# A change to a kernel

A Trainium2 kernel in raw Bass. Each change is traced through the code before it is run; then its result is given, and at the end why.

## The inputs

From the reference program:

~~~python
kernel_name = 'mk_seq_postln_d2_jaxref_r8_9afc93'
~~~

The reference program's inputs, by name, type and shape:

~~~text
L0_attn_hidden_states: float32 [4, 512, 256]
L0_attn_w_qkv: float32 [256, 768]
L0_attn_b_qkv: float32 [768]
L0_attn_w_out: float32 [256, 256]
L0_attn_b_out: float32 [256]
L0_ffn_amp_w: float32 [256, 256]
L0_ffn_amp_b: float32 [256]
L0_ffn_ph_w: float32 [256, 256]
L0_ffn_ph_b: float32 [256]
L0_ffn_ent_w: float32 [2, 256, 1024]
L0_ffn_ent_b: float32 [2, 1024]
L0_ffn_ent_pw: float32 [2, 1024, 256]
L0_ffn_ent_pb: float32 [2, 256]
L0_ffn_path_w: float32 [2, 2, 256, 256]
L0_ffn_path_b: float32 [2, 2, 256]
L0_ffn_phase: float32 [2, 2, 256]
L0_ffn_ln3_g: float32 [2, 256]
L0_ffn_ln3_b: float32 [2, 256]
L0_ffn_ln4_g: float32 [2, 256]
L0_ffn_ln4_b: float32 [2, 256]
L1_attn_cos: float32 [512, 16]
L1_attn_sin: float32 [512, 16]
L1_attn_Wq: float32 [256, 256]
L1_attn_Wk: float32 [256, 256]
L1_attn_Wv: float32 [256, 256]
L1_attn_Wo: float32 [256, 256]
L1_ffn_W1: float32 [6, 1024, 256]
L1_ffn_B1: float32 [6, 1024]
L1_ffn_W2: float32 [6, 256, 1024]
L1_ffn_B2: float32 [6, 256]
L1_ffn_LN_G: float32 [5, 256]
L1_ffn_LN_B: float32 [5, 256]
~~~

## The kernel

This version passes the check below. Parts that the changes do not touch are left out, as marked.

~~~python
from contextlib import ExitStack
import numpy as np
import concourse.bass as bass
from concourse import mybir
ALU = mybir.AluOpType
ACT = mybir.ActivationFunctionType
F32 = mybir.dt.float32
F32R = mybir.dt.float32r
I32 = mybir.dt.int32
P = 128
B, S, D = 4, 512, 256
RT = S // P
KC = D // P
NT = B * RT
H, DH = 16, 16
PAIRS = H // 2
SLOT = 64
# ... lines 18 to 35 left out
class Chain:
    def __init__(self, eng, sem):
        self.eng, self.sem, self.n = eng, sem, 0
    def step(self, instruction):
        instruction.then_inc(self.sem, 1)
        self.n += 1
    def settle(self):
        self.eng.wait_ge(self.sem, self.n)
# ... lines 44 to 52 left out
        ins = v.bn_stats(stats[:, k, :], tiles[k])
# ... lines 54 to 57 left out
        ins = v.bn_aggr(mv[:, k, :], stats[:, k, :])
# ... lines 59 to 90 left out
    def step(ins):
        chain.step(ins)
        chain.settle()
# ... lines 94 to 105 left out
def layernorm_steps(v, chain, w, r, xn, done, free=None):
# ... lines 107 to 112 left out
        ins = v.tensor_scalar(xn[:, k, :], r[:, k, :], w["mv"][:, k, 0:1], y[:, k:k + 1],
                              ALU.subtract, ALU.mult)
    ins.then_inc(done, 1)
def layernorm(*args):
    for _ in layernorm_steps(*args):
# ... lines 118 to 120 left out
def sb(stack, nc, name, shape, dt=F32):
    return stack.enter_context(nc.sbuf_tensor(name, shape, dt))
# ... lines 123 to 127 left out
def sems(stack, nc, names, of=""):
    return {n: stack.enter_context(nc.semaphore(of + n)) for n in names.split()}
def build(nc, A, out):
    g = Shared()
    top = ExitStack()
    with top:
        g.ps = top.enter_context(nc.psum_tensor("ps", [P, 8, 512], F32))
        g.ident = sb(top, nc, "ident", [P, P])
        g.ident_r = sb(top, nc, "ident_r", [P, P], F32R)
# ... lines 137 to 149 left out
        g.pre = sems(top, nc, "w1_in w2_in rows_in")
# ... lines 151 to 162 left out
        g.wave = sems(top, nc, "a_trig v_h a_hh v_gated g_zero v_c p_lin v_mv g_scale g_chain a_norm p_T a_th v_tl a_l1 v_l1 v_chain "
                      "v_scale", "wave_")
        g.second = sems(top, nc, "blocks_in g_ones p_unit a_exp a_v v_unit p_kv v_bd p_num v_att v_z p_attT a_atth v_attl "
                        "p_proj v_sum g_xa x3_out0 x3_out1 p_T a_xh v_xl a_w1 v_w1", "second_")
        g.feed = sems(top, nc, "p_T a_T v_T a_w v_w p_hid a_g v_gl p_out v_sum v_norm g_mul g_res g_bb "
# ... lines 168 to 179 left out
        g.heads = place(top, nc, "heads", 10 * D + 16)
# ... lines 181 to 184 left out
        g.small = place(top, nc, "small", 20 * D - 16)
        g.last_b = put(nc, "last_b", g.small, 20 * D - 16 - D, [D])
        attention0(nc, A, g, top)
        rest(nc, A, g, out)
# ... lines 189 to 212 left out
def work_table(when):
    table = {}
    for p, r, kind, arg in WORK_AT:
        if kind in PREVIOUS:
            used = when != "first"
# ... lines 218 to 221 left out
    for p, r, kind, arg in {"first": FIRST_AT, "loop": (), "last": LAST_AT}[when]:
        table[p, r] = (kind, arg)
    return dict(sorted(table.items()))
def group_at(p, r, when):
    return r == RT - 1 and p % 2 == 0 and (p > 0 or when != "first")
# ... lines 227 to 238 left out
class Uses:
    def __init__(self, before, per_entry, after):
        self.before, self.after = before, after
        self.lists = {when: per_entry(when) for when in ("first", "loop", "last")}
    def number(self, i, when, key):
        if when == "before":
            return self.before.index(key) + 1
        if when == "first":
            return len(self.before) + self.lists["first"].index(key) + 1
        start = len(self.before) + len(self.lists["first"])
# ... lines 249 to 253 left out
def attention0(nc, A, g, top):
    ps, ident, ident_r, xn = g.ps, g.ident, g.ident_r, g.xn
    x_in, x_res = g.hs[:, 0, :, :], g.hs[:, 1, :, :]
    GROUPS = H // 4
    UH = H // 2
    UC = 3 * D // 2
# ... lines 260 to 266 stand in the diff
             "v_bias v_matrix a_split v_split a_gate_h v_gate_l p_gate a_gate p_tail v_tail a_c")
    wqkv_h = put(nc, "wqkv_h", g.early, 0, [KC, 3 * D], F32R)
    wqkv_l = put(nc, "wqkv_l", g.early, 6 * D, [KC, 3 * D], F32R)
    x_h = put(nc, "x_h", g.early, 12 * D, [KC, S], F32R)
    x_l = put(nc, "x_l", g.early, 16 * D, [KC, S], F32R)
# ... lines 272 to 274 left out
    val = put(nc, "val", g.vals, 0, [RT, H, 2 * DH])
# ... lines 276 to 278 left out
    qkv = put(nc, "qkv", g.heads, 0, [RT, UC])
    q_stack = put(nc, "q_stack", g.heads, 6 * D, [UH, SLOT], F32R)
    k_stack = put(nc, "k_stack", g.heads, 8 * D, [UH, SLOT], F32R)
    heads_T = g.heads_T
    wout_h = put(nc, "wout_h", g.small, 0, [KC, D], F32R)
    wout_l = put(nc, "wout_l", g.small, 512, [KC, D], F32R)
# ... lines 285 to 289 left out
    wave_phase = put(nc, "wave_phase", g.small, 2720, [4, 4 * D // P])
# ... lines 291 to 298 left out
    neg_max = put(nc, "neg_max", g.small, 3392, [P], F32R)
# ... lines 300 to 304 left out
    stacks = ((q_stack, k_stack),
              (spare[:, 0:UH * SLOT].rearrange("p (h n) -> p h n", n=SLOT),
               spare[:, UH * SLOT:2 * UH * SLOT].rearrange("p (h n) -> p h n", n=SLOT)))
    first_banks = ((0, 1), (2, 3), (4, 5), (2, 3))
    flat = probs[:, :, :, :].rearrange("p a b c -> p (a b c)")
    raw_qkv = flat[:, 0:KC * 3 * D].rearrange("p (c n) -> p c n", c=KC)
    raw_out = flat[:, KC * 3 * D:KC * 4 * D].rearrange("p (c n) -> p c n", c=KC)
    x_dram = A["L0_attn_hidden_states"].rearrange("b (t p) d -> p b t d", p=P)
    work, outputs, exchange = ps[:, 5, :], ps[:, 6, :], ps[:, 7, :]
    block = g.block = top.enter_context(nc.Block())
    def tile_number(i, half, t):
        return RT * (2 * i + half) + t
    def entries(eng, entry):
        entry(0, "first")
# ... lines 319 to 324 left out
        at = SG_COL + (st - 1) * KC + c
        return g.bias_col[:, at:at + 1]
    HEADS_DONE = WORK.number(B - 2, "loop", ("project", (3, RT - 1))) if B > 2 else 0
    def wait(eng, sem, count):
        if not isinstance(count, int) or count > 0:
# ... lines 330 to 342 stand in the diff
        sp.dma_start(x_res, x_dram[:, 0, :, :]).then_inc(s["xres_in"], 16)
        sp.dma_start(g.w2_raw[:, :, :], A["L0_ffn_ent_w_T"][0].rearrange("(c p) n -> p c n", p=P)
                     ).then_inc(g.pre["w2_in"], 16)
        sp.dma_start(g.w1_raw[:, :, :].rearrange("p c (m d) -> p (c m) d", d=D),
                       A["L0_ffn_ent_pw"][0].rearrange("(c p) n -> p c n", p=P)).then_inc(g.pre["w1_in"], 16)
        for name, at, n in (("L0_ffn_amp_b", 0, 2), ("L0_ffn_ph_b", 2, 2)):
            sp.dma_start(bias_rows[at:at + n, :],
                         A[name].rearrange("(c p) -> c p", p=P)).then_inc(s["small_in"], 16)
        for name, at, n in (("L0_ffn_ent_b", 4, 2 * MC0), ("L1_ffn_B1", 20, BLOCKS * FC),
                            ("L1_ffn_LN_G", G_COL, (BLOCKS - 1) * KC), ("L1_ffn_LN_B", B_COL, (BLOCKS - 1) * KC)):
            sp.dma_start(bias_rows[at:at + n, :],
                         A[name].rearrange("l (c p) -> (l c) p", p=P)).then_inc(s["small_in"], 16)
        for st in range(STAGES - 1):
            name = ("L0_ffn_ln3", "L0_ffn_ln4")[st % 2]
            for which, at in (("_g", SG_COL), ("_b", SB_COL)):
                sp.dma_start(bias_rows[at + st * KC:at + (st + 1) * KC, :],
                             A[name + which][st // 2].rearrange("(c p) -> c p", p=P)).then_inc(s["small_in"], 16)
        sp.wait_ge(s["v_mod"], 1)
        sp.dma_start(mod_dram.rearrange("(p k) -> p k", p=P), wave_phase[:, 1, :]).then_inc(s["mod_out"], 16)
# ... lines 362 to 364 left out
        sp.dma_start(g.stage_c[:, :, :], A["L0_ffn_path_b"].rearrange("l w d -> (l w) d").unsqueeze(0)
                     .broadcast_to([P, 4, D])).then_inc(s["wave_rows_in"], 16)
        sp.dma_start(ent_pb, A["L0_ffn_ent_pb"].unsqueeze(0).broadcast_to([P, 2, D])).then_inc(s["wave_rows_in"], 16)
        sp.dma_start(g.last_b, A["L0_ffn_ln4_b"][1:2, :].broadcast_to([P, D])).then_inc(s["last_in"], 16)
        def max_row(i, when, pair):
            sp.wait_ge(s["ex_read"], EXCHANGE.number(i, when, ("neg", pair)) + 1)
            p = pair % PAIRS
            for o in range(2):
                row = o * SLOT + 3 * DH
# ... lines 374 to 376 left out
        def entry(i, when):
            if when != "last":
                sp.wait_ge(s["v_xT"], i + 1)
                sp.dma_start(x_in, x_dram[:, i + 1, :, :]).then_inc(s["x_in"], 16)
            for p in range(PAIRS):
                if p < PAIRS - 1 or when != "last":
                    max_row(i, when, p + 1)
                if p == 4 and when != "first":
                    sp.wait_ge(s["work_read"], WORK.number(i, when, ("out", 1)) + 1)
                    sp.dma_start(x_res, x_dram[:, i, :, :]).then_inc(s["xres_in"], 16)
                if p == 5 and when == "last":
                    sp.wait_ge(s["p_work"], WORK.number(i, when, ("entangle", (0, 1))))
                    for n, name in enumerate(("L1_attn_Wq", "L1_attn_Wk", "L1_attn_Wv", "L1_attn_Wo")):
                        sp.dma_start(raw_l1[:, n, :, :], A[name + "_T"].rearrange("(c p) n -> p c n", p=P)
# ... lines 391 to 394 left out
    def _(pool):
        pool.memset(val[:, :, :, DH:2 * DH], 1.0).then_inc(s["g_ones"], 1)
        pool.wait_ge(s["rope_in"], 32)
        chain = Chain(pool, s["g_chain"])
        def heads_of(t):
            return qkv[:, t, :].rearrange("p (h c d) -> p h c d", h=UH, c=3)
        def rotate(i, when, half, t):
            n = tile_number(i, half, t)
            if when == "before":
                pool.wait_ge(s["first_v"], n + 1)
# ... lines 405 to 415 left out
            chain.settle()
            pool.tensor_tensor(r, by_cos, by_sin, ALU.add).then_inc(s["g_rope"], 1)
        def values(half, t):
            u = half % 2
            pool.tensor_copy(val[:, t, u * UH:(u + 1) * UH, 0:DH], heads_of(t)[:, :, 2, :]
# ... lines 421 to 426 left out
        def stack_low(i, half, t):
            pool.wait_ge(s["a_stack"], tile_number(i, half, t) + 1)
            heads = qkv[:, t, :].rearrange("p (h c d) -> p h c d", h=UH, c=3)
            pool.tensor_tensor(q_stack[:, :, DH:2 * DH], heads[:, :, 0, :],
                            q_stack[:, :, 0:DH].bitcast(F32), ALU.subtract)
            pool.tensor_tensor(k_stack[:, :, 2 * DH:3 * DH], heads[:, :, 1, :],
                            k_stack[:, :, 0:DH].bitcast(F32), ALU.subtract).then_inc(s["stack_low"], 1)
# ... lines 434 to 441 left out
        def residual_bias(b):
            pool.wait_ge(s["xres_in"], 16 * b + 16)
            pool.tensor_tensor(x_res, x_res, bcast(b_out[:, :], 1, [P, RT, D]), ALU.add
                               ).then_inc(s["g_res"], 1)
        def entry(i, when):
            table = work_table(when)
            for p in range(PAIRS):
                for r in range(RT):
# ... lines 450 to 460 left out
                    if when != "first" and (p, r) == (PAIRS - 1, 0):
                        keep(i - 1, when == "last")
                    if when != "first" and (p, r) == (PAIRS - 1, 2):
                        residual_bias(i)
        for t in range(RT):
            rotate(-1, "before", 2, t)
            values(2, t)
# ... lines 468 to 473 stand in the diff
        keep(B - 1)
    @block.scalar
    def _(act):
# ... lines 477 to 490 stand in the diff
            if kind == "x_T":
                act.activation(x_h[:, arg, :], work, ACT.Copy).then_inc(s["a_xT"], 1)
            elif kind == "att_T":
                act.activation(att_h[:, arg, :], work, ACT.Copy).then_inc(s["a_attT"], 1)
            else:
                act.activation(g.xT_h[:, i - 1, arg, :], work, ACT.Copy).then_inc(s["a_nT"], 1)
        def stack_high(i, half, t, pair=stacks[0]):
            q_s, k_s = pair
            act.wait_ge(s["g_rope"], tile_number(i, half, t) + 1)
            heads = qkv[:, t, :].rearrange("p (h c d) -> p h c d", h=UH, c=3)
            act.activation(q_s.rearrange("p h (n d) -> p h n d", d=DH)[:, :, 0:3:2, :],
                           bcast(heads[:, :, 0, :], 2, [P, UH, 2, DH]), ACT.Copy)
            act.activation(k_s.rearrange("p h (n d) -> p h n d", d=DH)[:, :, 0:2, :],
                           bcast(heads[:, :, 1, :], 2, [P, UH, 2, DH]), ACT.Copy).then_inc(s["a_stack"], 1)
# ... lines 505 to 520 left out
        def matrix_high(st):
# ... lines 522 to 525 left out
            else:
                for c in range(KC):
                    ins = act.activation(g.stage_w_h[:, st, c, :], src[:, c, :], ACT.Copy, scale=row_gain(st, c))
# ... lines 529 to 535 left out
        raw_loads = [(raw_gate[:, :, n * D:(n + 1) * D], A[name].rearrange("(c p) n -> p c n", p=P), "gate_in")
                     for n, name in enumerate(("L0_ffn_amp_w", "L0_ffn_ph_w"))]
        raw_loads += [(raw_path[:, n, :, :], A["L0_ffn_path_w"][n // 2, n % 2].rearrange("(c p) n -> p c n", p=P),
                       "path_in") for n in range(4)]
        ent_dram = A["L0_ffn_ent_w_T"][1].rearrange("(c p) n -> p c n", p=P)
        raw_loads += [(g.xn[:, 1, :, :], ent_dram[:, 0:4, :], "ent_in"), (x_in, ent_dram[:, 4:8, :], "ent_in"),
                      (raw_pw1, A["L0_ffn_ent_pw"][1].rearrange("(c p) n -> p c n", p=P), "ent_in")]
# ... lines 543 to 546 left out
        def entry(i, when):
            table = work_table(when)
            for p in range(PAIRS):
                for r in range(RT):
# ... lines 551 to 555 left out
                    if r == 2 and p % 2 == 0 and (p or when != "first"):
# ... lines 557 to 566 left out
                        gate_weights_high()
                    if when == "last" and (p, r) in MATRIX_HIGH_AT:
                        matrix_high(MATRIX_HIGH_AT[p, r])
        def first_copies(t):
            act.wait_ge(s["first_s"], t + 1)
# ... lines 572 to 583 stand in the diff
                act.wait_ge(s["first_s"], t - 1)
            stack_high(-1, 2, t, stacks[t % 2])
            if t:
                first_copies(t - 1)
        act.wait_ge(s["out_in"], 16)
        act.activation(wout_h[:, :, :], raw_out, ACT.Copy).then_inc(s["wsplit_h"], 1)
        first_copies(RT - 1)
        stack_high(-1, 3, 0)
        act.activation(wave_phase[:, 2, 0:1], wave_phase[:, 3, 0:1], ACT.Exp)
        entries(act, entry)
        copy_outputs(B - 1, "last", GROUPS - 1, ("group", GROUPS - 2))
        for n in range(4):
            gate_function(act, g, n)
        for c in range(KC):
            act.wait_ge(s["p_tail"], c + 1)
            act.activation(att_h[:, c, :], ps[:, c, :], ACT.Copy).then_inc(s["a_attT"], 1)
        act.wait_ge(s["v_split"], STAGES)
# ... lines 601 to 613 left out
    def _(pe):
        pe.wait_ge(s["ident_in"], 16)
        def max_pass(i, p, t, unit_at):
            if p % UP == 0:
                if unit_at[1] == "before":
                    pe.wait_ge(s["first_copied"], 2 * (t + 1))
# ... lines 620 to 623 left out
            for o in range(2):
                n = (i * PAIRS + p) * 2 * RT + 2 * t + o
                rows = slice(o * SLOT, (o + 1) * SLOT)
# ... lines 627 to 629 left out
        def score_pass(i, p, r):
            j = J_ORDER[r]
            if r == 0:
                pe.wait_ge(s[f"m_row{p % 2}"], 32 * (i * (PAIRS // 2) + p // 2 + 1))
            wait(pe, s["a_exp"], ((i * PAIRS + p) * RT + r) * 2 - (0 if r == 0 else 1))
            for o in range(2):
                rows = slice(o * SLOT, (o + 1) * SLOT)
                pe.matmul(ps[:, score_bank(r, o), 0:COLS[j]], heads_T[rows, p // UP, 1, p % UP, j * P:(j + 1) * P],
                          heads_T[rows, p // UP, 0, p % UP, j * P:S], start=True, stop=True).then_inc(s["p_score"], 1)
        def value_pass(i, q, r):
# ... lines 640 to 645 left out
            for h in range(4):
                rows = 2 * DH * h
                mm = pe.matmul(outputs[rows:rows + 2 * DH, j * P:S], val[:, j, 4 * q + h, :],
# ... lines 649 to 652 left out
        def max_rows(i, when, p, pair):
            pe.wait_ge(s["v_neg"], pair + 3)
            pe.wait_ge(s["ex_read"], EXCHANGE.number(i, when, ("neg", p)))
            pe.transpose(exchange[:, 0:P].bitcast(F32R), neg_max[:, :], ident_r[:, :]).then_inc(s["p_ex"], 1)
        def transpose_outputs(i, when, q):
            pe.wait_ge(s["a_out"], i * GROUPS + q + 2)
            pe.wait_ge(s["ex_read"], EXCHANGE.number(i, when, ("group", q if when != "after" else -1)))
            for t in range(RT):
                mm = pe.transpose(exchange[:, t * P:(t + 1) * P], out_T[:, t * P:(t + 1) * P], ident[:, :])
            mm.then_inc(s["p_ex"], 1)
        def project(bank, half, t):
            u, n = half % 2, 0
            for c in range(KC):
                for x, w in ((x_h, wqkv_h), (x_h, wqkv_l), (x_l, wqkv_h)):
# ... lines 667 to 670 left out
        def turn_stack(bank, heads):
            for p in range(UP):
                mm = pe.transpose(bank[:, p * P:(p + 1) * P].bitcast(F32R),
                                  heads[:, 2 * p:2 * p + 2, :].rearrange("p a b -> p (a b)"), ident_r[:, :])
            return mm
        def project_out(bank, half):
            for t in (2 * half, 2 * half + 1):
                n = 0
                for c in range(KC):
                    for x, w in ((att_h, wout_h), (att_h, wout_l), (att_l, wout_h)):
# ... lines 681 to 684 left out
        def use_work(i, when, kind, arg):
# ... lines 686 to 693 left out
            elif kind == "bias":
                pe.wait_ge(s["small_in"], 96 + 16 * 2 * (STAGES - 1))
                mm = pe.transpose(work[:, 0:BIAS_COLS], bias_rows[:, :], ident[0:BIAS_COLS, 0:BIAS_COLS])
# ... lines 697 to 717 left out
            else:
                if kind == "x_T":
                    pe.wait_ge(s["x_in"], 16 * (i + 2))
                    src = x_in
# ... lines 722 to 727 left out
                for t in range(RT):
                    mm = pe.transpose(work[:, t * P:(t + 1) * P], src[:, t, arg * P:(arg + 1) * P], ident[:, :])
            mm.then_inc(s["p_work"], 1)
            if kind == "stack":
                pe.wait_ge(s["ex_read"], EXCHANGE.number(i, when, (kind, arg)))
                mm = turn_stack(exchange, q_stack)
# ... lines 734 to 746 stand in the diff
                        value_pass(i, p // 2 - 1, r + 2)
                    elif p == 0 and r < 2 and when != "first":
                        value_pass(i - 1, GROUPS - 1, r + 2)
                    if r == 1 and (p < PAIRS - 1 or when != "last"):
                        max_rows(i, when, p + 1, i * PAIRS + p + 1)
# ... lines 752 to 755 left out
        def first_project(half, t, bank):
            project(ps[:, bank, :], half, t).then_inc(s["first_p"], 1)
        def first_stack(t):
            pe.wait_ge(s["stack_low"], t + 1)
            for bank, heads in zip(first_banks[t], stacks[t % 2][::-1]):
                mm = turn_stack(ps[:, bank, :], heads)
            mm.then_inc(s["first_s"], 1)
        pe.wait_ge(s["x_in"], 16)
        for c in range(KC):
            for t in range(RT):
                mm = pe.transpose(ps[:, c, t * P:(t + 1) * P], x_in[:, t, c * P:(c + 1) * P], ident[:, :])
            mm.then_inc(s["first_T"], 1)
        pe.wait_ge(s["v_xT"], 1)
        pe.wait_ge(s["wsplit_l"], 1)
        for t in range(RT):
            first_project(2, t, 2 + t)
        pe.wait_ge(s["const_v"], 1)
        first_stack(0)
        pe.wait_ge(s["wsplit_l"], 2)
        first_project(3, 0, 6)
        pe.wait_ge(s["first_v"], 2)
        first_stack(1)
        first_project(3, 1, 7)
        pe.wait_ge(s["first_v"], 4)
        first_stack(2)
        max_pass(0, 0, 0, (-1, "before"))
        pe.wait_ge(s["first_copied"], 4)
        first_stack(3)
        max_pass(0, 0, 1, (-1, "before"))
        pe.wait_ge(s["first_copied"], 6)
        first_project(3, 2, 4)
        max_pass(0, 0, 2, (-1, "before"))
        first_project(3, 3, 5)
# ... lines 789 to 798 stand in the diff
            value_pass(B - 1, GROUPS - 1, r)
        def turn_tail(src, bank):
            for c in range(KC):
                for t in range(RT):
                    mm = pe.transpose(ps[:, bank + c, t * P:(t + 1) * P], src[:, t, c * P:(c + 1) * P], ident[:, :])
                mm.then_inc(s["p_tail"], 1)
# ... lines 805 to 825 left out
        gate_product(pe, g, 11)
    @block.vector
    def _(v):
        chain = Chain(v, s["v_chain"])
        for name in ("work_read", "ex_read", "a_out", "v_norm", "g_x1"):
# ... lines 831 to 836 stand in the diff
        chain.settle()
        chain.step(v.tensor_scalar(sin_full, sin_half, ROUND_MAGIC, None, ALU.subtract))
        chain.settle()
        before = phase
        for c in TWO_PI:
            chain.step(v.scalar_tensor_tensor(turn, sin_full, -c, before, ALU.mult, ALU.add))
# ... lines 843 to 859 stand in the diff
            for o in range(2):
                v.wait_ge(s["p_max"], (i * PAIRS + p) * 2 * RT + 2 * t + o + 1)
                v.tensor_tensor_reduce(
                    ps[:, o, 0:(t + 1) * P], ps[:, o, 0:(t + 1) * P], q_mask[:, S - (t + 1) * P:S],
                    1.0, MASKED, ALU.add, ALU.max,
                    top_score[:, p % 2, o * RT + t:o * RT + t + 1]).then_inc(s["v_max"], 1)
        def negate(i, p):
            v.wait_ge(s["v_max"], (i * PAIRS + p + 1) * 2 * RT + 2)
            v.tensor_scalar(neg_max[:, 0:2 * RT], top_score[:, p % 2, :], -1.0, None,
                            ALU.mult).then_inc(s["v_neg"], 1)
        def take_rows(i, when, key, pair, half):
            v.wait_ge(s["p_ex"], EXCHANGE.number(i, when, ("neg", key)))
            wait(v, s[f"m_row{pair}"], 32 * half)
            v.tensor_copy(neg_rows[:, pair, :], ps[0:2 * RT, 7, 0:P]).then_inc(s["ex_read"], 1)
        def take_outputs(i, when, q):
            v.wait_ge(s["p_ex"], EXCHANGE.number(i, when, ("group", q if when != "after" else -1)))
            o = exchange.rearrange("p (t h d) -> p t h d", t=RT, h=4)
            chain.step(v.reciprocal(inv[:, :, :], o[:, :, :, DH]))
            chain.settle()
            q = q % GROUPS
            v.tensor_tensor(
                att[:, :, 4 * q * DH:4 * (q + 1) * DH].rearrange("p t (h d) -> p t h d", h=4),
                o[:, :, :, 0:DH], bcast(inv[:, :, :], 3, [P, RT, 4, DH]), ALU.mult).then_inc(s["ex_read"], 1)
        def low(i, when, kind, c):
            b = i + 1 if kind == "x_T" else i - 1
            v.wait_ge(s[{"x_T": "a_xT", "att_T": "a_attT", "next_T": "a_nT"}[kind]], KC * b + c + 1)
            if kind == "x_T":
                high, dst = x_h[:, c, :], x_l[:, c, :]
# ... lines 888 to 891 left out
            v.tensor_tensor(dst, work, high.bitcast(F32), ALU.subtract).then_inc(s["work_read"], 1)
            if kind == "x_T" and c == KC - 1:
                v.sem_inc(s["v_xT"], 1)
        def take_work(i, when, kind, arg):
# ... lines 896 to 906 left out
            elif kind == "entangle":
                l, c = arg
                chain.settle()
# ... lines 910 to 913 left out
            elif kind == "constant":
                chain.settle()
# ... lines 916 to 918 left out
            elif kind == "offset":
                chain.settle()
# ... lines 921 to 925 left out
            else:
                v.wait_ge(s["g_res"], i)
# ... lines 928 to 930 left out
        def add_identity(n):
            for c in range(KC):
                ins = v.tensor_tensor(raw_path[:, n, c, c * P:(c + 1) * P], raw_path[:, n, c, c * P:(c + 1) * P],
                                      ident[:, :], ALU.add)
# ... lines 935 to 946 left out
        def prepare():
# ... lines 948 to 968 left out
            v.tensor_tensor(g.gate_l, raw_gate, g.gate_h.bitcast(F32), ALU.subtract).then_inc(s["v_gate_l"], 1)
# ... lines 970 to 973 left out
            chain.settle()
# ... lines 975 to 990 left out
        def entry(i, when):
# ... lines 992 to 995 left out
            for n, (p, r) in enumerate(slots):
# ... lines 997 to 1018 left out
                if (p, r) == (4, 0) and when != "first":
# ... lines 1020 to 1023 left out
        def weights_low(u):
            cols = slice(u * UC, (u + 1) * UC)
            v.wait_ge(s["wsplit_h"], u + 1)
            v.tensor_tensor(wqkv_l[:, :, cols], raw_qkv[:, :, cols], wqkv_h[:, :, cols].bitcast(F32),
                            ALU.subtract).then_inc(s["wsplit_l"], 1)
        def first_add(half, t, bank):
            n = tile_number(-1, half, t)
            u = half % 2
            v.wait_ge(s["first_p"], n + 1)
# ... lines 1033 to 1035 left out
            v.tensor_tensor(qkv[:, t, :], ps[:, bank, 0:UC], b_qkv[:, u * UC:(u + 1) * UC], ALU.add
                            ).then_inc(s["first_v"], 1)
        def first_low(t):
            v.wait_ge(s["a_stack"], t + 1)
            heads = qkv[:, t, :].rearrange("p (h c d) -> p h c d", h=UH, c=3)
            q_s, k_s = stacks[t % 2]
# ... lines 1042 to 1061 stand in the diff
        first_low(1)
        first_add(2, 3, 5)
        first_low(2)
        first_add(3, 0, 6)
        first_low(3)
        first_add(3, 1, 7)
        v.wait_ge(s["const_in"], 32)
        maximum(0, 0, 0)
        maximum(0, 0, 1)
        first_add(3, 2, 4)
        maximum(0, 0, 2)
# ... lines 1073 to 1084 stand in the diff
        take_outputs(B - 1, "after", GROUPS - 1)
        for c in range(KC):
            v.wait_ge(s["a_attT"], KC * (B - 1) + c + 1)
            v.tensor_tensor(att_l[:, c, :], ps[:, c, :], att_h[:, c, :].bitcast(F32), ALU.subtract
                            ).then_inc(s["v_tail"], 1)
        v.wait_ge(s["g_res"], B)
# ... lines 1091 to 1095 left out
        for _ in normalise(B, "after"):
            pass
        square(v, g, chain, 0)
        for c in range(KC):
            v.wait_ge(s["a_nT"], KC * (B - 1) + c + 1)
            v.tensor_tensor(g.xT_l[:, B - 1, c, :], ps[:, 2 + c, :], g.xT_h[:, B - 1, c, :].bitcast(F32), ALU.subtract
# ... lines 1102 to 1104 left out
        for n in range(2):
            rows = g.stage_c_hl[32:64, n:STAGES:2, :]
            ins = v.tensor_tensor(rows, g.stage_c[32:64, 1 - n:STAGES:2, :], rows.bitcast(F32), ALU.subtract)
# ... lines 1108 to 1110 left out
def gate_product(pe, g, n):
    b, w, m = n // 4, n // 2 % 2, n % 2
    if n >= 4:
        pe.wait_ge(g.first["a_gate"], n - 3)
    k = 0
    for c in range(KC):
        cols = slice(w * D + m * P, w * D + (m + 1) * P)
        for wt, x in ((g.gate_h, g.xT_h), (g.gate_h, g.xT_l), (g.gate_l, g.xT_h)):
            mm = pe.matmul(gate_bank(g, n), wt[:, c, cols], x[:, b, c, :], start=(k == 0), stop=(k == 5))
            k += 1
    mm.then_inc(g.first["p_gate"], 1)
def gate_function(act, g, n):
    b, w, m = n // 4, n // 2 % 2, n % 2
    act.wait_ge(g.first["p_gate"], n + 1)
    act.activation((g.amp, g.tanh)[w][:, b, m, :], gate_bank(g, n), (ACT.Sigmoid, ACT.Tanh)[w],
                   bias=g.bias_col[:, 2 * w + m:2 * w + m + 1]).then_inc(g.first["a_gate"], 1)
def half_angle(act, g, b):
    act.wait_ge(g.first["a_gate"], 4 * (b + 1))
    act.activation(g.half[:, b, :, :], g.tanh[:, b, :, :], ACT.Sin, scale=PI_F32 / 2).then_inc(g.wave["a_trig"], 1)
def whole_angle(act, g, b):
    act.wait_ge(g.wave["a_trig"], 2 * b + 1)
    act.activation(g.tanh[:, b, :, :], g.tanh[:, b, :, :], ACT.Sin, scale=PI_F32).then_inc(g.wave["a_trig"], 1)
# ... lines 1133 to 1136 left out
def gated(v, g, chain, b):
    v.wait_ge(g.wave["a_trig"], 2 * b + 2)
    chain.settle()
    chain.step(v.tensor_tensor(g.half[:, b, :, :], g.half[:, b, :, :], g.tanh[:, b, :, :], ALU.add))
    chain.settle()
# ... lines 1142 to 1146 left out
def gated_low(v, g, b):
    v.wait_ge(g.wave["a_hh"], b + 1)
    v.tensor_tensor(g.xT_l[:, b, :, :], g.amp[:, b, :, :], g.xT_h[:, b, :, :].bitcast(F32), ALU.subtract
                    ).then_inc(g.wave["v_gated"], 1)
def rest(nc, A, g, out):
    ps, ident, xn, hs, block = g.ps, g.ident, g.xn, g.hs, g.block
    first, wave, second, feed = g.first, g.wave, g.second, g.feed
# ... lines 1154 to 1173 left out
    NORM = SMALL + 3 * NUM + 4 * P // DH
    mv = put(nc, "norm_mv", g.small, NORM, [4, RT, 2])
    scale = put(nc, "norm_scale", g.small, NORM + 8 * RT, [4, RT])
# ... lines 1177 to 1242 left out
    def _(sp):
        sp.wait_ge(first["p_work"], WORK.number(B - 1, "last", ("constant", 1)))
        sp.dma_start(last_g, A["L0_ffn_ln4_g"][1:2, :].broadcast_to([P, D])).then_inc(rows_in, 16)
        sp.dma_start(g.w1_raw[:, :, :], A["L1_ffn_W1_T"][0].rearrange("(c p) n -> p c n", p=P)).then_inc(w1_in, 16)
        sp.wait_ge(wave["p_lin"], 1)
        sp.dma_start(blocks, A["c_blocks"]).then_inc(second["blocks_in"], 16)
        sp.wait_ge(wave["v_l1"], 1)
        sp.dma_start(g.w2_raw[:, :, :], A["L1_ffn_W2_T"][0].rearrange("(c p) n -> p c n", p=P)).then_inc(w2_in, 16)
        sp.wait_ge(wave["a_norm"], number("sum", B - 1))
        for tile, name in ((g.mlp_b2, "L1_ffn_B2"), (g.mlp_g, "L1_ffn_LN_G"), (g.mlp_b, "L1_ffn_LN_B")):
            sp.dma_start(tile, A[name].unsqueeze(0).broadcast_to([P, *A[name].shape])).then_inc(rows_in, 16)
        def load_w1(k):
            sp.dma_start(g.w1_raw[:, :, :], A["L1_ffn_W1_T"][k].rearrange("(c p) n -> p c n", p=P)).then_inc(w1_in, 16)
        def load_w2(k):
            sp.dma_start(g.w2_raw[:, :, :], A["L1_ffn_W2_T"][k].rearrange("(c p) n -> p c n", p=P)).then_inc(w2_in, 16)
# ... lines 1258 to 1287 left out
    def _(pool):
        pool.wait_ge(first["p_work"], WORK.number(B - 1, "last", ("constant", 1)))
# ... lines 1290 to 1294 left out
        pool.wait_ge(first["p_gate"], 4 * B)
        pool.memset(v1[:, :, :, :, P:P + 1], 1.0).then_inc(second["g_ones"], 1)
        chain = Chain(pool, wave["g_chain"])
# ... lines 1298 to 1312 left out
        for b in range(B):
# ... lines 1314 to 1316 left out
            pool.tensor_tensor(g.x_a[:, b * RT:(b + 1) * RT, :], hs[:, b % 2, :, :],
                               bcast(g.mlp_b2[:, 0, :], 1, [P, RT, D]), ALU.add
                               ).then_inc(second["g_xa"] if b < B - 1 else feed["g_res"], 1)
# ... lines 1320 to 1323 left out
        for i in range(0, LAST):
            for b in range(B):
# ... lines 1326 to 1330 left out
                pool.tensor_tensor(g.x_a[:, rows, :], g.x_a[:, rows, :],
                                   bcast(g.mlp_b[:, i, :], 1, [P, RT, D]), ALU.add).then_inc(feed["g_res"], 1)
        for b in range(B):
            rows = slice(b * RT, (b + 1) * RT)
            pool.wait_ge(feed["g_res"], turn_of(LAST - 1, b) + 1)
# ... lines 1336 to 1338 left out
    def _(pe):
# ... lines 1340 to 1368 left out
        def unit(b, at):
# ... lines 1370 to 1379 left out
            for c in range(KC):
                if j < KC:
                    cols = slice(j * P, (j + 1) * P)
                    parts = ((g.wq_h[:, c, cols], g.xT_h[:, b, c, :]), (g.wq_h[:, c, cols], g.xT_l[:, b, c, :]),
                             (g.wq_l[:, c, cols], g.xT_h[:, b, c, :]))
                else:
                    cols = slice((j - KC) * P, (j - KC + 1) * P)
# ... lines 1387 to 1392 left out
        def key_values(b):
            pe.wait_ge(second["g_ones"], 1)
# ... lines 1395 to 1535 left out
        pe.wait_ge(first["v_tail"], 3 * KC)
# ... lines 1537 to 1540 left out
        pe.wait_ge(first["v_split"], STAGES)
        linear(0, 0)
        linear(0, 1)
        pe.wait_ge(first["a_gate"], 4 * B)
# ... lines 1545 to 1614 left out
    def _(act):
        def normalise(st, b):
            scale, shift = factors(act, "stage", st, b)
# ... lines 1618 to 1628 left out
        def output_of_wave(b):
            scale, shift = factors(act, "sum", b)
# ... lines 1631 to 1634 left out
        def unit(b, at):
# ... lines 1636 to 1643 left out
            if j >= KC:
                if b == 0:
                    act.wait_ge(second["g_ones"], 1)
# ... lines 1647 to 1657 left out
        def normalise_next(b):
            scale, shift = factors(act, "next", b)
# ... lines 1660 to 1743 left out
        for st in range(END):
# ... lines 1745 to 1747 left out
            if st == 0:
                act.wait_ge(first["l1_in"], 64)
# ... lines 1750 to 1827 left out
    def _(v):
        chain = Chain(v, wave["v_chain"])
# ... lines 1830 to 1856 left out
        def moments(st, b):
            v.wait_ge(wave["p_lin"], st * B + b + 1)
            if st + b == 0:
                v.wait_ge(first["g_x1"], B + 1)
            yield from statistics(banks(b), ("stage", st, b))
        def low(st, b):
            for c in range(KC):
                v.wait_ge(wave["a_th"], st * 2 * B + 2 * b + c + 1)
                v.tensor_tensor(g.xT_l[:, b, c, :], ps[:, 2 * b + c, :], g.xT_h[:, b, c, :].bitcast(F32),
                                ALU.subtract).then_inc(wave["v_tl"], 1)
# ... lines 1867 to 1877 left out
        def output_low(b, c):
            v.wait_ge(wave["a_th"], wave_done(b, c))
            v.tensor_tensor(g.xT_l[:, b, c, :], ps[:, turn_bank(b, c), :], g.xT_h[:, b, c, :].bitcast(F32),
                            ALU.subtract).then_inc(wave["v_tl"], 1)
# ... lines 1882 to 1921 left out
        def attention_low(b):
            for c in range(KC):
                v.wait_ge(second["a_atth"], KC * b + c + 1)
                v.tensor_tensor(att_l[:, c, :], ps[:, 5 + c, :], att_h[:, c, :].bitcast(F32),
                                ALU.subtract).then_inc(second["v_attl"], 1)
# ... lines 1927 to 1935 left out
        def next_low(b, c):
            v.wait_ge(second["a_xh"], KC * b + c + 1)
            v.tensor_tensor(g.xT_l[:, b, c, :], ps[:, 7, :], g.xT_h[:, b, c, :].bitcast(F32),
                            ALU.subtract).then_inc(second["v_xl"], 1)
# ... lines 1940 to 1943 left out
        def low_next(i, b):
            for c in range(KC):
# ... lines 1946 to 1951 left out
                v.tensor_tensor(g.xT_l[:, b, c, :], src, g.xT_h[:, b, c, :].bitcast(F32),
                                ALU.subtract).then_inc(feed["v_T"], 1)
        def gelu_low(i, b, f):
            n = b * FC + f
            v.wait_ge(feed["a_g"], i * HB + n + 1)
            v.tensor_tensor(G_l[b % 2][f], G32[n % 4], G_h[b % 2][f].bitcast(F32),
                            ALU.subtract).then_inc(feed["v_gl"], 1)
        def residual(i, b):
# ... lines 1960 to 1962 left out
            elif i or b == B - 1:
                v.wait_ge(feed["g_res"], turn_of(i, b) - B + 1)
# ... lines 1965 to 1986 left out
        def last_tile(t):
# ... lines 1988 to 2001 left out
            v.tensor_scalar(xn[:, b % 2, t, :], row, g.lnw["mv"][:, t, 0:1], g.lnw["y"][:, t:t + 1],
                            ALU.subtract, ALU.mult).then_inc(feed["v_y"], 1)
# ... lines 2004 to 2047 left out
        for st in range(END):
# ... lines 2049 to 2054 left out
            if st == 2:
                v.wait_ge(wave["a_l1"], 4)
                v.tensor_tensor(g.wo_l, raw_l1[:, 3, :, :], g.wo_h.bitcast(F32), ALU.subtract).then_inc(wave["v_l1"], 1)
# ... lines 2058 to 2117 left out
        for c in range(KC):
            v.wait_ge(second["a_w1"], c + 1)
            v.tensor_tensor(w1_l[:, c, :], g.w1_raw[:, c, :], w1_h[:, c, :].bitcast(F32),
                            ALU.subtract).then_inc(second["v_w1"], 1)
# ... lines 2122 to 2177 left out
def shape_constants():
# ... lines 2179 to 2188 left out
    heads = (q[:, None] // DH == q[None, :] // DH).astype(np.float32)
# ... lines 2190 to 2192 left out
def kernel(**inputs):
# ... lines 2194 to 2197 left out
    A = {name: nc.dram_tensor(name, a.shape, mybir.dt.from_np(a.dtype), kind="ExternalInput").ap()
# ... lines 2199 to 2203 left out
~~~

## The check

Each version is built for the chip and then run in the instruction-level simulator with its race detector on. The run must end, and the outputs must be finite and agree with the reference within bounds. A version can fail by a data race, a semaphore race, a deadlock, NaN or inf, wrong values, a read of memory that it has not written, or a refusal by the build. The simulator fills memory that was never written with NaN and refuses most reads of bytes that still belong to an earlier tile.

## Change 1, to the kernel above

~~~diff
--- before.py
+++ after.py
@@ -260,7 +260,7 @@
     UP = UH // 2
     COLS = [S - P * i for i in range(RT)]
     OFF = [sum(COLS[:i]) for i in range(RT)]
-    s = g.first = sems(top, nc, "ident_in rope_in const_in first_T first_p first_v first_s first_copied qkv_in out_in wsplit_h wsplit_l const_v mask_v x_in xres_in g_res g_ones "
+    s = g.first = sems(top, nc, "ident_in rope_in const_in first_T first_p first_v first_s first_copied qkv_in0 qkv_in1 out_in wsplit_h wsplit_l g_wout const_v mask_v x_in xres_in g_res g_ones "
              "p_work work_read p_ex ex_read a_xT a_attT a_nT v_xT g_rope g_chain g_val a_stack stack_low "
              "p_max v_max v_neg m_row0 m_row1 p_score a_exp g_sel p_out a_out v_chain v_norm g_x1 "
              "phase_in v_turn a_sin v_mod mod_out mod_in small_in wave_rows_in path_in gate_in ent_in l1_in last_in "
@@ -330,13 +330,14 @@
             eng.wait_ge(sem, count)
     @block.sync
     def _(sp):
+        sp.dma_start(x_in, x_dram[:, 0, :, :]).then_inc(s["x_in"], 16)
         sp.dma_start(ident[:, :], A["c_ident"]).then_inc(s["ident_in"], 16)
         sp.dma_start(wave_phase[:, 0, :], A["L0_ffn_phase"].rearrange("l w d -> (l w d)")
                      .rearrange("(p k) -> p k", p=P)).then_inc(s["phase_in"], 16)
-        sp.dma_start(x_in, x_dram[:, 0, :, :]).then_inc(s["x_in"], 16)
         sp.dma_start(rope[:, :, :, :], A["c_rope"]).then_inc(s["rope_in"], 16)
         sp.dma_start(b_qkv[:, :], A["L0_attn_b_qkv"].unsqueeze(0).broadcast_to([P, 3 * D])
                      ).then_inc(s["rope_in"], 16)
+        sp.dma_start(raw_out, A["L0_attn_w_out"].rearrange("(c p) n -> p c n", p=P)).then_inc(s["out_in"], 16)
         sp.dma_start(q_mask[:, :], A["c_qmask"]).then_inc(s["const_in"], 16)
         sp.dma_start(b_out[:, :], A["L0_attn_b_out"].unsqueeze(0).broadcast_to([P, D])
                      ).then_inc(s["const_in"], 16)
@@ -468,6 +469,9 @@
         for t in range(RT):
             rotate(-1, "before", 3, t)
         stack_low(-1, 3, 0)
+        pool.wait_ge(s["wsplit_h"], 3)
+        pool.tensor_tensor(wout_l[:, :, :], raw_out, wout_h[:, :, :].bitcast(F32),
+                           ALU.subtract).then_inc(s["g_wout"], 1)
         pool.wait_ge(s["const_in"], 32)
         residual_bias(0)
         entries(pool, entry)
@@ -477,14 +481,10 @@
         w_dram = A["L0_attn_w_qkv"].rearrange("(c p) n -> p c n", p=P)
         for u in range(2):
             cols = slice(u * UC, (u + 1) * UC)
-            act.dma_start(raw_qkv[:, :, cols], w_dram[:, :, cols]).then_inc(s["qkv_in"], 16)
-        act.dma_start(raw_out, A["L0_attn_w_out"].rearrange("(c p) n -> p c n", p=P)
-                      ).then_inc(s["out_in"], 16)
-        act.wait_ge(s["v_turn"], 1)
-        act.activation(wave_phase[:, 2, :], wave_phase[:, 1, :], ACT.Sin, scale=0.5).then_inc(s["a_sin"], 1)
-        act.activation(wave_phase[:, 3, :], wave_phase[:, 1, :], ACT.Sin).then_inc(s["a_sin"], 1)
+            act.dma_start(raw_qkv[:, :, cols], w_dram[:, :, cols]).then_inc(s[f"qkv_in{u}"], 16)
         def weights_high(u):
             cols = slice(u * UC, (u + 1) * UC)
+            act.wait_ge(s[f"qkv_in{u}"], 16)
             act.activation(wqkv_h[:, :, cols], raw_qkv[:, :, cols], ACT.Copy).then_inc(s["wsplit_h"], 1)
         def high(i, when, kind, arg):
             act.wait_ge(s["p_work"], WORK.number(i, when, (kind, arg)))
@@ -572,12 +572,14 @@
             for n, bank in zip((1, 0), first_banks[t]):
                 act.activation(heads_T[:, 0, n, :, t * P:(t + 1) * P], ps[:, bank, :].rearrange("p (b c) -> p b c", c=P),
                                ACT.Copy).then_inc(s["first_copied"], 1)
-        act.wait_ge(s["qkv_in"], 32)
         weights_high(0)
         for c in range(KC):
             act.wait_ge(s["first_T"], c + 1)
             act.activation(x_h[:, c, :], ps[:, c, :], ACT.Copy).then_inc(s["a_xT"], 1)
         weights_high(1)
+        act.wait_ge(s["v_turn"], 1)
+        act.activation(wave_phase[:, 2, :], wave_phase[:, 1, :], ACT.Sin, scale=0.5).then_inc(s["a_sin"], 1)
+        act.activation(wave_phase[:, 3, :], wave_phase[:, 1, :], ACT.Sin).then_inc(s["a_sin"], 1)
         act.wait_ge(s["mask_v"], 1)
         for t in range(RT):
             if t >= 2:
@@ -734,13 +736,16 @@
                 mm.then_inc(s["p_ex"], 1)
         def entry(i, when):
             table = work_table(when)
+            if i == 1:
+                pe.wait_ge(s["g_wout"], 1)
             for p in range(PAIRS):
                 for r in range(RT):
                     if p + 2 < PAIRS:
                         max_pass(i, p + 2, r, (i, when))
                     elif when != "last":
                         max_pass(i + 1, p + 2 - PAIRS, r, (i, when))
-                    score_pass(i, p, r)
+                    if (i, p, r) != (0, 0, 0):
+                        score_pass(i, p, r)
                     if p % 2 and r >= 2:
                         value_pass(i, p // 2, r - 2)
                     elif p % 2 == 0 and r < 2 and p:
@@ -789,10 +794,11 @@
         max_pass(0, 0, 3, (-1, "before"))
         for t in range(RT):
             max_pass(0, 1, t, (-1, "before"))
-            if t == 1:
+            if t == 0:
                 pe.wait_ge(s["first_v"], 8)
                 max_rows(-1, "before", 0, 0)
-        pe.wait_ge(s["wsplit_l"], 3)
+            if t == 2:
+                score_pass(0, 0, 0)
         pe.wait_ge(s["g_ones"], 1)
         entries(pe, entry)
         for r in range(2, RT):
@@ -831,6 +837,17 @@
             v.sem_inc(s[name], 1)
         v.sem_inc(s["v_max"], 2)
         v.sem_inc(s["v_neg"], 2)
+        v.memset(neg_max[:, :].bitcast(F32), 0.0)
+        for pair in stacks:
+            for heads in pair:
+                ins = v.memset(heads[:, :, 3 * DH:SLOT].bitcast(F32), 0.0)
+        chain.step(ins)
+        chain.settle()
+        for _, heads in stacks:
+            ins = v.memset(heads[:, :, 3 * DH:3 * DH + 1].bitcast(F32), 1.0)
+        ins.then_inc(s["mask_v"], 1)
+        v.wait_ge(s["ident_in"], 16)
+        v.tensor_copy(ident_r[:, :], ident[:, :]).then_inc(s["const_v"], 1)
         v.wait_ge(s["phase_in"], 16)
         phase, turn, sin_half, sin_full = (wave_phase[:, n, :] for n in range(4))
         chain.step(v.tensor_scalar(sin_half, phase, float(1 / (2 * np.pi)), ROUND_MAGIC, ALU.mult, ALU.add))
@@ -843,17 +860,6 @@
             chain.settle()
             before = turn
         v.tensor_scalar(turn, turn, PI_F32, -PI_F32, ALU.min, ALU.max).then_inc(s["v_turn"], 1)
-        v.wait_ge(s["ident_in"], 16)
-        v.tensor_copy(ident_r[:, :], ident[:, :]).then_inc(s["const_v"], 1)
-        v.memset(neg_max[:, :].bitcast(F32), 0.0)
-        for pair in stacks:
-            for heads in pair:
-                ins = v.memset(heads[:, :, 3 * DH:SLOT].bitcast(F32), 0.0)
-        chain.step(ins)
-        chain.settle()
-        for _, heads in stacks:
-            ins = v.memset(heads[:, :, 3 * DH:3 * DH + 1].bitcast(F32), 1.0)
-        ins.then_inc(s["mask_v"], 1)
         def maximum(i, p, t):
             if t == 0:
                 v.wait_ge(s["v_neg"], i * PAIRS + p + 1)
@@ -1042,20 +1048,20 @@
             v.tensor_tensor(q_s[:, :, DH:2 * DH], heads[:, :, 0, :], q_s[:, :, 0:DH].bitcast(F32), ALU.subtract)
             v.tensor_tensor(k_s[:, :, 2 * DH:3 * DH], heads[:, :, 1, :], k_s[:, :, 0:DH].bitcast(F32),
                             ALU.subtract).then_inc(s["stack_low"], 1)
+        weights_low(0)
+        for c in range(KC):
+            v.wait_ge(s["a_xT"], c + 1)
+            ins = v.tensor_tensor(x_l[:, c, :], ps[:, c, :], x_h[:, c, :].bitcast(F32), ALU.subtract)
+        ins.then_inc(s["v_xT"], 1)
+        weights_low(1)
         v.wait_ge(s["a_sin"], 2)
         chain.step(v.tensor_tensor(turn, sin_half, sin_half, ALU.mult))
         chain.settle()
         chain.step(v.scalar_tensor_tensor(turn, turn, -2.0, sin_full, ALU.mult, ALU.add))
         chain.settle()
         v.tensor_scalar(turn, turn, 1.0, None, ALU.add).then_inc(s["v_mod"], 1)
-        for c in range(KC):
-            v.wait_ge(s["a_xT"], c + 1)
-            ins = v.tensor_tensor(x_l[:, c, :], ps[:, c, :], x_h[:, c, :].bitcast(F32), ALU.subtract)
-        ins.then_inc(s["v_xT"], 1)
-        weights_low(0)
         v.wait_ge(s["rope_in"], 32)
         first_add(2, 0, 2)
-        weights_low(1)
         first_add(2, 1, 3)
         first_low(0)
         first_add(2, 2, 4)
@@ -1073,12 +1079,9 @@
         first_add(3, 3, 5)
         maximum(0, 0, 3)
         negate(0, 0)
-        v.wait_ge(s["wsplit_h"], 3)
-        v.tensor_tensor(wout_l[:, :, :], raw_out, wout_h[:, :, :].bitcast(F32),
-                        ALU.subtract).then_inc(s["wsplit_l"], 1)
         for t in range(RT):
             maximum(0, 1, t)
-            if t == 1:
+            if t == 0:
                 take_rows(-1, "before", 0, 0, 0)
         negate(0, 1)
         entries(v, entry)
~~~

### Trace

1. The hunks, in order.
   - Semaphores: `qkv_in` becomes `qkv_in0`/`qkv_in1`, and `g_wout` is new.
   - SP: the `x_in` load moves to the front. The `raw_out` load moves here from ACT and still increments `out_in`.
   - Pool: after `stack_low(-1, 3, 0)` it waits `wsplit_h` >= 3, writes `wout_l` from `raw_out` and `wout_h`, and increments `g_wout`.
   - ACT: each `weights_high(u)` has its own load wait. The two Sin activations move after `weights_high(1)`.
   - PE: it waits `g_wout` at `i == 1`. `score_pass(0, 0, 0)` leaves the entry and runs at t == 2 of the startup loop. `max_rows` moves from t == 1 to t == 0. `pe.wait_ge(s["wsplit_l"], 3)` is removed.
   - Vector: memsets and the `ident_r` copy go before the phase work. `weights_low`, `x_l` and the modulation steps are reordered. `wout_l` is removed, and `take_rows` moves to t == 0.

2. Load semaphores. Formerly `qkv_in` >= 32 covered both loads. Now `weights_high(0)` waits `qkv_in0` >= 16 and `weights_high(1)` waits `qkv_in1` >= 16, with one DMA on each. The Trainium skill's DMA page says the full 16 means that all the data has landed, and here no other DMA shares the count. `out_in` also has a single DMA, and ACT waits 16 before `wout_h`. The loads are sound.

3. Does the Vector/ACT startup still make progress?
   - Vector runs memsets, waits `ident_in`, copies `ident_r`, waits `phase_in` and raises `v_turn`. None of these needs ACT.
   - ACT does `weights_high(0)` (`wsplit_h` = 1), the x_h copies (`a_xT` = 1, 2) and `weights_high(1)` (`wsplit_h` = 2), then waits `v_turn`.
   - Vector's `weights_low(0)`, x_l and `weights_low(1)` need exactly those counts. Then it waits `a_sin` >= 2, which follows.
   - `turn` is overwritten only after `a_sin` >= 2, so both Sin reads are finished.

   No cycle appears.

4. Mask setup. The zero memsets still precede the 1.0 memsets, with `chain.settle()` between. ACT waits `mask_v` >= 1 before the stacks, and PE waits `const_v` >= 1 before `first_stack(0)`. For the transpose of `neg_max`, PE waits `v_neg` >= 3, later in Vector's order. These reads are ordered.

5. `wsplit_l` counts. Vector now gives 1 and 2. PE waits 1 before `first_project(2, ...)` and 2 before `first_project(3, 0, 6)`. The third wait is gone with its increment. Among printed lines nothing still asks for 3.

6. Can the early `score_pass(0, 0, 0)` deadlock?
   - PE at t == 0: `max_pass(0, 1, 0)`, then `first_v` >= 8, `v_neg` >= 3 (initial 2 plus `negate(0, 0)`), then the transpose into bank 7 and `p_ex`.
   - Vector: `negate(0, 0)`, `maximum(0, 1, 0)`, and `take_rows`, which waits that `p_ex`. Then `ex_read` rises.
   - SP: `max_row(-1, "before", 0)` waits that `ex_read` and sends the two rows that bring `m_row0` to 32.
   - PE at t == 2: `score_pass` waits `m_row0` >= 32. The `a_exp` target is 0, so that wait is skipped.

   Vector needs only `max_pass` results already issued, so the chain closes.

7. PSUM banks for the early score. `score_bank` is left out. Banks 2 to 5 were last read by ACT's copies and by `first_add`. `max_pass(0, 0, 3)` waits `first_copied` >= 2 * (3 + 1) = 8, and `first_v` >= 8 covers all eight projections. Bank 7 was last read by `first_add(3, 1, 7)`, inside those eight. No startup reader remains there.

8. Does `max_row` write under a reader? PE's pair-0 max passes come before the `max_rows` transpose in its queue, and matmuls complete in program order on TensorE. The later `max_pass(0, 1, t)` read pair index 1. Those accesses are separated.

9. The new Pool operation. `raw_out`, `wout_h` and `wout_l` are SBUF float data, legal for GpSimd. `wsplit_h` = 3 is ACT's third increment, after `out_in`, so both inputs exist. PE's `g_wout` wait at `i == 1` puts `wout_l` before the output projections, provided none runs in entry 0; that table is left out. The consumer of the result has a wait.

10. What about the source, `raw_out`? It is `flat[:, KC * 3 * D:KC * 4 * D]`, columns 1536 to 2047 of `probs`. `probs` receives the exponentials of the scores; its shape and the ACT exponential lines are left out. Question: what holds the first exponentials until Pool has read `raw_out`?
    - Before the change, Vector's read ended with `wsplit_l` = 3, and PE waited for 3 before `entries(pe, entry)`. Thus no score, and no exponential, preceded that read. The wait guarded `probs` as well as `wout_l`.
    - Now the read is Pool's, and its own increment is `g_wout`. The name is new, so unchanged hidden lines cannot wait on it. Its only wait is on PE at `i == 1`, after nearly a whole entry of scores and exponentials.

11. Could some other chain order Pool's read before those writes?
    - ACT's last startup wait on Pool is `stack_high(-1, 3, 0)`, on `g_rope` >= 5. Pool gives that at `rotate(-1, "before", 3, 0)`, before three more rotates, `stack_low` and the subtraction.
    - PE waits `g_ones`, Pool's first memset. Its score chain goes through `first_v`, `v_neg`, `p_ex`, `ex_read` and `m_row0`, none from Pool after the subtraction.
    - A later `stack_low` from entry 0 could order later work, but `score_pass(0, 0, 0)` sits before any entry, and the next scores are paced by `a_exp`.

    Pool program order does not bind ACT.

12. Do the early writes reach columns 1536 to 2047? One pair with two heads has 2 * (512 + 384 + 256 + 128) = 2560 score columns. If a pair's buffer is contiguous at the start of `flat`, pair 0 covers the raw area. If heads are the outer axis, pair 1 covers it. Either comes early in entry 0. The exact index is unseen, but `raw_out` lies in the low part of a reused probability buffer. An ACT write unordered with Pool's read follows.

13. The forecast weighs a removed double-purpose wait against hidden exponential lines. Semaphores, banks and progress hold. The likely first failure is a write-after-read race on `probs`: ACT's first exponentials against Pool's read of `raw_out`. If schedules happened to let the read overlap actual values, `wout_l` would be wrong, but the race report should come first.

Verdict before the run: it fails with a data race (chance of passing: 14 in 100).

### Result

The version failed with a data race.

~~~text
RaceCondition: Single-core race (core 0)
WRITE(probs_81) without proper synchronization with prior op READ(probs_81) which is Pool instruction #45, but this WRITE is only synchronized with Pool instructions through #30.
Prior Instruction I-313 :  PL TensorTensor wait:S[wsplit_h]>=3 out=[dt.float32r@wout_l_86_set:[[512, 128], [1, 512]]] in=[dt.float32@probs_81_set+1536:[[5120, 128], [1, 512]], dt.float32@wout_h_85_set:[[512, 128], [1, 512]]] op=AluOpType.subtract  update:S[g_wout]++1
Current Instruction I-923 : ACT Activation wait:S[p_score]>=2 out=[dt.float32@probs_81_set+1280:[[5120, 128], [1, 512]]] in=[dt.float32@ps_set+1536:[[4096, 128], [1, 512]], 0, 1, 0] func=ActivationFunctionType.Exp  update:S[a_exp]++1
~~~

## Trying a fix

Step 10 found it. Pool #45, I-313, reads probs columns 1536 to 2047; ACT's I-923 writes 1280 to 1791 after only `p_score` >= 2. ACT must wait for `g_wout` before its entries; waiting there leaves PE's early score in place.

~~~diff
--- before.py
+++ after.py
@@ -593,4 +593,5 @@
         stack_high(-1, 3, 0)
         act.activation(wave_phase[:, 2, 0:1], wave_phase[:, 3, 0:1], ACT.Exp)
+        act.wait_ge(s["g_wout"], 1)
         entries(act, entry)
         copy_outputs(B - 1, "last", GROUPS - 1, ("group", GROUPS - 2))
~~~

Every exponential now follows the completion of Pool's subtraction, so no write of `probs` can meet that read. Pool's printed needs from ACT, `wsplit_h` 3 and the `a_stack` count for `stack_high(-1, 3, 0)`, are raised before the new wait, so no cycle shows. The left-out lines of `rotate` could hold a wait that closes one, and the race may have hidden a later fault in the reordered startup. Both look unlikely. Chance of passing: 88 in 100.

The patched version passed the check.

The pass confirms that the wait orders Pool's read before the entries' writes without deadlock; the patched version was not run on a chip. It cures the fault and gives up overlap of the first exponentials with Pool's last startup work. "Every exponential" is false: the startup `ACT.Exp` on `wave_phase` precedes the wait. "ACT must wait" also overstates: a PE wait before `score_pass(0, 0, 0)` would order them. The forecast's view of `rotate` guessed at left-out lines.

## Why change 1 failed

The deciding rule, from the Trainium skill, is that engines run independently and only semaphores order them. Before the change, Vector's read raised the count that `pe.wait_ge(s["wsplit_l"], 3)` awaited ahead of every score, so that line protected the source buffer as well as the result. A chip could be harmed too: an early Exp would corrupt `wout_l`. Whether its timing does so is not run.

The trace in hindsight. Steps 10 and 11 decided it and hold, with `g_rope` >= 5 recounted as 4 + 1. Step 12 rested on the unseen shape of `probs`. The message settles it: with rows of 5120 columns, head `o` = 1 of pair 0 already overlaps, the first of the step's two cases, and 2560 columns per pair agree with 2 * 1280. Step 7 rested on the left-out `score_bank`; the message shows this score read at 1536, bank 3, within its assumed 2 to 5. Step 9's proviso about entry 0 concerns left-out lines; the patched version keeps the PE wait at `i == 1`, and its run reported no race there.

To carry over. When an operation moves to another engine or a wait for its completion is deleted, list the source buffer's later writers as well as the result's readers, and check that each such writer is still ordered after the read, by its own wait or through a chain of waits, especially where the source is a view of a reused buffer.
